# Folding the per-sample output sums into ScalarE's relu through its accumulator output, with one shared relu scratch tile and the semaphores reworked to match

A Trainium2 kernel in raw Bass, reviewed for correctness before it was run.

## The reference

~~~python
import numpy as np
import jax
import jax.numpy as jnp
def _softmax(x, axis=-1):
    return jax.nn.softmax(x, axis=axis)
def _gelu(x):
    return jax.nn.gelu(x, approximate=True)
def _silu(x):
    return jax.nn.silu(x)
def _sigmoid(x):
    return jax.nn.sigmoid(x)
def _layernorm(x, axis=-1, eps=1e-05):
    m = jnp.mean(x, axis=axis, keepdims=True)
    v = jnp.var(x, axis=axis, keepdims=True)
    return (x - m) / jnp.sqrt(v + eps)
def _scatter_add(tgt, idx, src, axis=0):
    return tgt.at[idx].add(src)
def _segment_sum(src, seg, n):
    return jax.ops.segment_sum(src, seg, n)
kernel_name = 'mk_rec_standalone_d1_rec_r8_745814'
def setup_inputs(seed: int=0):
    np.random.seed(seed)
    _w = jnp.asarray
    def _rec_inputs():
        import jax
        import jax.numpy as jnp
        _rk = jax.random.key(seed)
        r_x0 = -0.000292821 + 1.00034 * jax.random.normal(jax.random.fold_in(_rk, 1), (512, 32, 64), jnp.float32)
        return r_x0
    r_x0 = _rec_inputs()
    def _L0_rec_setup():
        import jax, jax.numpy as jnp
        import numpy as np
        B, M, D = (256, 32, 64)
        SIZES = (128, 128, 128)
        def _cin(x0, Ws, bs):
            h = x0
            outs = []
            n = len(Ws)
            for i in range(n):
                H = h.shape[1]
                Wk = Ws[i].reshape(Ws[i].shape[0], H, M)
                xk = jax.nn.relu(jnp.einsum('bhd,bmd,ohm->bod', h, x0, Wk) + bs[i][None, :, None])
                if i != n - 1:
                    half = xk.shape[1] // 2
                    outs.append(xk[:, :half])
                    h = xk[:, half:]
                else:
                    outs.append(xk)
            return jnp.concatenate([o.sum(axis=-1) for o in outs], axis=1)
        key = jax.random.key(seed)
        ks = jax.random.split(key, 7)
        x0 = jax.random.normal(ks[0], (B, M, D), dtype=jnp.float32)
        inp = {'x0': x0}
        prev = M
        for i, s in enumerate(SIZES):
            inp[f'W{i + 1}'] = jax.random.normal(ks[1 + 2 * i], (s, prev * M), dtype=jnp.float32) * 0.05
            inp[f'b{i + 1}'] = jnp.zeros((s,), dtype=jnp.float32)
            prev = s // 2 if i != len(SIZES) - 1 else s
        return inp
    _L0_rec_all = _L0_rec_setup()
    _L0_rec_in = {k: v for k, v in _L0_rec_all.items() if k in ('W1', 'b1', 'W2', 'b2', 'W3', 'b3')}
    del _L0_rec_all
    return {'r_x0': r_x0, 'L0_rec_W1': _L0_rec_in['W1'], 'L0_rec_b1': _L0_rec_in['b1'], 'L0_rec_W2': _L0_rec_in['W2'], 'L0_rec_b2': _L0_rec_in['b2'], 'L0_rec_W3': _L0_rec_in['W3'], 'L0_rec_b3': _L0_rec_in['b3']}
def reference(r_x0, L0_rec_W1, L0_rec_b1, L0_rec_W2, L0_rec_b2, L0_rec_W3, L0_rec_b3):
    import jax
    import jax.numpy as jnp
    def _L0_rec_ref(x0, W1, b1, W2, b2, W3, b3):
        import jax, jax.numpy as jnp
        import numpy as np
        B, M, D = (256, 32, 64)
        SIZES = (128, 128, 128)
        def _cin(x0, Ws, bs):
            h = x0
            outs = []
            n = len(Ws)
            for i in range(n):
                H = h.shape[1]
                Wk = Ws[i].reshape(Ws[i].shape[0], H, M)
                xk = jax.nn.relu(jnp.einsum('bhd,bmd,ohm->bod', h, x0, Wk) + bs[i][None, :, None])
                if i != n - 1:
                    half = xk.shape[1] // 2
                    outs.append(xk[:, :half])
                    h = xk[:, half:]
                else:
                    outs.append(xk)
            return jnp.concatenate([o.sum(axis=-1) for o in outs], axis=1)
        return _cin(x0, (W1, W2, W3), (b1, b2, b3))
    y = _L0_rec_ref(r_x0, L0_rec_W1, L0_rec_b1, L0_rec_W2, L0_rec_b2, L0_rec_W3, L0_rec_b3)
    return y
_drawn_inputs = setup_inputs
def setup_inputs(seed=0):
    import zlib
    import numpy as np
    out = dict(_drawn_inputs(seed))
    spreads = {'L0_rec_b1': (0.0, 0.34), 'L0_rec_b2': (0.0, 0.398), 'L0_rec_b3': (0.0, 0.358)}
    factors = {}
    for name, (base, spread) in spreads.items():
        noise = np.random.default_rng([zlib.crc32(name.encode()), seed]).standard_normal(out[name].shape)
        drawn = base * np.exp(spread * noise) if base else spread * noise
        out[name] = jnp.asarray(drawn.astype(out[name].dtype))
    for name, factor in factors.items():
        out[name] = (out[name] * factor).astype(out[name].dtype)
    return out
~~~

## The kernel before

This version passed the check below.

~~~python
import concourse.bass as bass
from concourse import mybir
from contextlib import ExitStack
import numpy as np
B, M, D = 512, 32, 64
HID, OUT = 64, 128
TOK = B * D
T = 512
BT = T // D
TILES = TOK // T
BLK = 32
NB = 128 // BLK
XC = M // NB
ROWS = 128 + XC
G = 4
Q = 4
MIXED = 2
PARTS = {1: 2, 2: 1}
HEADS = 2
WARM = 4
XSLOTS, PSLOTS, HSLOTS, LSLOTS = 4, 4, 4, 3
BANKS = 2
BLOCKS = B // 128
def x_rows():
    n = np.arange(ROWS)
    return (n % BLK + XC * (n // BLK)) % M
def shift_rows():
    p = np.arange(128)[:, None]
    return p % BLK, x_rows()[p + np.arange(XC)[None, :]]
def live(t):
    return 0 <= t < TILES
def kind(i, layer, q):
    if layer == 0:
        return "plain" if i < HEADS else "pool"
    return ("vector", "pool", "mixed" if PARTS[layer] else "plain", "pool")[q]
def parts(i, layer, q):
    k = kind(i, layer, q)
    return slice(G, G) if k == "plain" else slice(G - PARTS[layer], G) if k == "mixed" else slice(0, G)
def chunk_order(layer):
    whole = [G * MIXED + c for c in range(G - PARTS[layer])]
    return [c for c in range(G * Q) if c not in whole] + whole
ORDER = {layer: chunk_order(layer) for layer in (1, 2)}
NP = {layer: G * (Q - 1) + PARTS[layer] for layer in (1, 2)}
def spread_by_act(t):
    return t == 0
GROUPS = [(i, layer, q) for i in range(TILES + 2) for layer in range(3) if live(i - layer)
          for q in range(Q if layer else 1)]
def numbered(*kinds):
    return {g: n for n, g in enumerate(g for g in GROUPS if kind(*g) in kinds)}
POOL_NO, VECTOR_NO, PLAIN_NO = numbered("pool", "mixed"), numbered("vector"), numbered("plain", "mixed")
SPLIT_NO, SLOT_NO = numbered("pool", "vector", "mixed"), numbered("pool", "plain", "mixed")
SPLITS, SLOTTED = list(SPLIT_NO), list(SLOT_NO)
LAYER_NO = {u: n for n, u in enumerate((i, layer) for i in range(TILES + 2) for layer in range(3) if live(i - layer))}
LAYERS = list(LAYER_NO)
USE_NO = {u: n for n, u in enumerate((i, layer, lay) for i in range(TILES + 2) for layer in range(3) if live(i - layer)
                                     for lay in range(2 if layer else 1))}
USES = list(USE_NO)
def cin_kernel(nc, xrows, xdup, w1, w1t, w2, w3, bias, ident_in, out):
    f32, f32r = mybir.dt.float32, mybir.dt.float32r
    ALU, ACT, AX = mybir.AluOpType, mybir.ActivationFunctionType, mybir.AxisListType
    ctx = ExitStack()
    with ctx:
        def sb(name, shape, dt=f32):
            return ctx.enter_context(nc.sbuf_tensor(name, shape, dt))
        def ps(name, shape):
            return ctx.enter_context(nc.psum_tensor(name, shape, f32))
        def sem(name):
            return ctx.enter_context(nc.semaphore(name))
        W5 = sb("W5", [128, OUT])
        W1H, W1L = sb("W1H", [128, G, OUT], f32r), sb("W1L", [128, G, OUT], f32r)
        WF = {n: sb(f"WF{n}", [128, G * Q - NP[n], OUT]) for n in (1, 2)}
        WH = {n: sb(f"WH{n}", [128, NP[n], OUT], f32r) for n in (1, 2)}
        WL = {n: sb(f"WL{n}", [128, NP[n], OUT], f32r) for n in (1, 2)}
        bias_sb = sb("bias_sb", [128, 3])
        ident = sb("ident", [128, 128])
        X = sb("X", [128, XSLOTS, XC, T])
        XD = sb("XD", [128, T])
        H = [sb("H2", [128, 2, T]), sb("H3", [128, 2, T])]
        ZN = sb("ZN", [128, T])
        ZS = sb("ZS", [128, PSLOTS, G, T])
        ZH = sb("ZH", [128, HSLOTS, G, T], f32r)
        ZL = sb("ZL", [128, LSLOTS, G, T], f32r)
        R12 = sb("R12", [128, T])
        R3 = sb("R3", [128, T])
        S12 = sb("S12", [128, B + BT])
        S3 = sb("S3", [128, B])
        W1 = X[:, 2, 0, :].rearrange("p (g o) -> p g o", g=G)
        W1T = X[:, 2, 1, :].rearrange("p (g o) -> p g o", g=G)
        staged = X[:, 3, :, :].rearrange("p j (g o) -> p (j g) o", g=G)
        WS = {1: staged[:, 0:NP[1], :], 2: staged[:, NP[1]:NP[1] + NP[2], :]}
        OUTS = X[:, 0, 0:2, :].rearrange("p a (b c) -> p (a b) c", b=2)
        ACC = [ps(f"ACC{n}", [128, T]) for n in range(BANKS)]
        HP = [ps(f"HP{n}", [128, T]) for n in range(BANKS)]
        ZP = ps("ZP", [128, G, T])
        TR = [ZP[:, n, :] for n in range(BLOCKS)]
        w1_loaded, w5_loaded = sem("w1_loaded"), sem("w5_loaded")
        ws_loaded = [sem("ws_loaded2"), sem("ws_loaded3")]
        wf_loaded = [sem("wf_loaded2"), sem("wf_loaded3")]
        bias_loaded, ident_loaded = sem("bias_loaded"), sem("ident_loaded")
        w1_summed, w1_high, w1_low = sem("w1_summed"), sem("w1_high"), sem("w1_low")
        w_high, w_low = sem("w_high"), sem("w_low")
        cleared, blank = sem("cleared"), sem("blank")
        x_head = [sem(f"x_head{n}") for n in range(HEADS)]
        x_loaded = [sem(f"x_loaded{n}") for n in range(XSLOTS)]
        xd_loaded = sem("xd_loaded")
        lay0_loaded = [sem("lay0_loaded2"), sem("lay0_loaded3")]
        lay1_loaded = [sem("lay1_loaded2"), sem("lay1_loaded3")]
        operand_copied = sem("operand_copied")
        narrow_ready, narrow_used = sem("narrow_ready"), sem("narrow_used")
        product_ready, vector_ready = sem("product_ready"), sem("vector_ready")
        plain_used = sem("plain_used")
        high_ready, high_used = sem("high_ready"), sem("high_used")
        low_by_pool, low_by_dve, low_used = sem("low_by_pool"), sem("low_by_dve"), sem("low_used")
        hidden_done = [sem("hidden_done2"), sem("hidden_done3")]
        relu_done = [sem(f"relu_done{n}") for n in range(3)]
        sums12, sums3 = sem("sums12"), sem("sums3")
        tr_done, tr12_done = sem("tr_done"), sem("tr12_done")
        outs_ready, out12_ready, stored = sem("outs_ready"), sem("out12_ready"), sem("stored")
        block = ctx.enter_context(nc.Block())
        def wait_low(engine, g):
            if kind(*g) == "vector":
                engine.wait_ge(low_by_dve, VECTOR_NO[g] + 1)
            else:
                engine.wait_ge(low_by_pool, POOL_NO[g] + 1)
        def wait_relu(engine, i, layer):
            engine.wait_ge(relu_done[layer], i - layer + 1)
        def spread_hidden(engine, t, layer):
            engine.wait_ge(hidden_done[layer], t + 1)
            lay0, lay1 = H[layer][:, 0, :], H[layer][:, 1, :]
            src = HID if layer == 0 else 0
            rows = lay0[src:src + HID, :]
            engine.dma_start(lay0[HID - src:2 * HID - src, :], rows).then_inc(lay0_loaded[layer], 16)
            engine.dma_start(lay1[BLK:BLK + HID, :], rows).then_inc(lay1_loaded[layer], 16)
            engine.dma_start(lay1[0:BLK, :], rows[BLK:HID, :]).then_inc(lay1_loaded[layer], 16)
            engine.dma_start(lay1[128 - BLK:128, :], rows[0:BLK, :]).then_inc(lay1_loaded[layer], 16)
        @block.sync
        def _(sp):
            def load_x(t):
                src = bass.AP(xrows.tensor, t * ROWS * T, [[T, 128], [1, XC * T]])
                to = X[:, t % XSLOTS, :, :].rearrange("p j t -> p (j t)")
                sp.dma_start(to, src).then_inc(x_loaded[t % XSLOTS], 16)
            def load_x_half(t, half):
                src = bass.AP(xrows.tensor, (t * ROWS + G * half) * T, [[T, 128], [1, G * T]])
                to = X[:, t, G * half:G * half + G, :].rearrange("p j t -> p (j t)")
                sp.dma_start(to, src).then_inc(x_loaded[t] if half else x_head[t], 16)
            def load_xd(t):
                if t >= 1:
                    sp.wait_ge(operand_copied, USE_NO[t - 1, 0, 0] + 1)
                sp.dma_start(XD[:, :], xdup[t, :, :]).then_inc(xd_loaded, 16)
            def load_weights(w, wd):
                n = NP[w + 1]
                sp.dma_start(WS[w + 1], wd[:, 0:n, :]).then_inc(ws_loaded[w], 16)
                sp.dma_start(WF[w + 1][:, :, :], wd[:, n:G * Q, :]).then_inc(wf_loaded[w], 16)
            load_xd(0)
            load_x_half(0, 0)
            sp.dma_start(W1, w1[:, 0:G, :]).then_inc(w1_loaded, 16)
            sp.dma_start(W1T, w1t).then_inc(w1_loaded, 16)
            sp.dma_start(W5[:, :], w1[:, G, :]).then_inc(w5_loaded, 16)
            load_x_half(0, 1)
            sp.dma_start(bias_sb[:, :], bias).then_inc(bias_loaded, 16)
            load_xd(1)
            load_x_half(1, 0)
            load_weights(0, w2)
            load_x_half(1, 1)
            load_weights(1, w3)
            sp.dma_start(ident[:, :], ident_in).then_inc(ident_loaded, 16)
            for i in range(TILES + 2):
                t = i + 1
                if live(t) and t >= HEADS:
                    load_xd(t)
                    if t == 2:
                        sp.wait_ge(w1_low, 1)
                        sp.wait_ge(plain_used, HEADS)
                    if t == 3:
                        sp.wait_ge(w_low, 2)
                    if t >= XSLOTS:
                        sp.wait_ge(product_ready, SLOT_NO[t - XSLOTS + 2, 2, Q - 1] + 1)
                    load_x(t)
                if live(i) and not spread_by_act(i):
                    spread_hidden(sp, i, 0)
                if live(i - 1) and not spread_by_act(i - 1):
                    spread_hidden(sp, i - 1, 1)
            for n in range(BLOCKS - 1):
                sp.wait_ge(outs_ready, n + 1)
                sp.dma_start(out[128 * n:128 * n + 128, :], OUTS[:, n, :]).then_inc(stored, 16)
            last = BLOCKS - 1
            sp.wait_ge(out12_ready, 1)
            sp.dma_start(out[128 * last:B, 0:OUT], OUTS[:, last, 0:OUT]).then_inc(stored, 16)
            sp.wait_ge(outs_ready, BLOCKS)
            sp.dma_start(out[128 * last:B, OUT:2 * OUT], OUTS[:, last, OUT:2 * OUT]).then_inc(stored, 16)
            sp.wait_ge(stored, 16 * (BLOCKS + 1))
        @block.vector
        def _(dve):
            nc.vector.memset(S12[HID:2 * HID, 0:BT], 0.0).then_inc(cleared, 1)
            nc.vector.memset(S12[0:HID, B:B + BT], 0.0).then_inc(cleared, 1)
            def sum_w1():
                dve.wait_ge(w1_loaded, 32)
                w = W1[:, 1:G, :]
                nc.vector.tensor_tensor(w, w, W1T[:, 1:G, :], ALU.add).then_inc(w1_summed, 1)
            def low_w1():
                dve.wait_ge(w1_high, 1)
                nc.vector.tensor_tensor(W1L[:, :, :], W1, W1H[:, :, :], ALU.subtract).then_inc(w1_low, 1)
            def low_weights(w):
                dve.wait_ge(w_high, w + 1)
                nc.vector.tensor_tensor(WL[w + 1][:, :, :], WS[w + 1], WH[w + 1][:, :, :], ALU.subtract).then_inc(w_low, 1)
            def product(i, layer, q):
                g = i, layer, q
                t, u = i - layer, USE_NO[i, layer, q // 2]
                dve.wait_ge(operand_copied, u + 1)
                if layer == 0:
                    if i < HEADS:
                        dve.wait_ge(x_head[i], 16)
                    else:
                        dve.wait_ge(x_loaded[i % XSLOTS], 16 * (i // XSLOTS + 1))
                p, c = HP[u % BANKS][:, :].ap
                h = bass.AP(HP[u % BANKS][:, :].tensor, HP[u % BANKS][:, :].offset, [list(p), [0, G], list(c)])
                x = X[:, t % XSLOTS, G * (q % 2):G * (q % 2) + G, :]
                if kind(*g) == "vector":
                    if VECTOR_NO[g] >= 1:
                        dve.wait_ge(low_by_dve, VECTOR_NO[g])
                    nc.vector.tensor_tensor(ZP[:, :, :], h, x, ALU.mult).then_inc(vector_ready, 1)
                    return
                m = SLOT_NO[g]
                if m >= PSLOTS:
                    before = SLOTTED[m - PSLOTS]
                    if kind(*before) != "pool":
                        dve.wait_ge(plain_used, PLAIN_NO[before] + 1)
                    if kind(*before) != "plain":
                        dve.wait_ge(low_by_pool, POOL_NO[before] + 1)
                nc.vector.tensor_tensor(ZS[:, m % PSLOTS, :, :], h, x, ALU.mult).then_inc(product_ready, 1)
            def narrow(i):
                u = USE_NO[i, 0, 0]
                if i < HEADS:
                    dve.wait_ge(x_loaded[i], 16)
                if i >= 1:
                    dve.wait_ge(narrow_used, i)
                nc.vector.tensor_tensor(ZN[:, :], HP[u % BANKS][:, :], X[:, i % XSLOTS, G, :],
                                        ALU.mult).then_inc(narrow_ready, 1)
            def low(i, layer, q):
                n = SPLIT_NO[i, layer, q]
                if n >= LSLOTS:
                    dve.wait_ge(low_used, n - LSLOTS + 1)
                dve.wait_ge(high_ready, n + 1)
                nc.vector.tensor_tensor(ZL[:, n % LSLOTS, :, :], ZP[:, :, :], ZH[:, n % HSLOTS, :, :],
                                        ALU.subtract).then_inc(low_by_dve, 1)
            def sum12(i):
                lo, hi = (0 if live(i) else HID), (2 * HID if live(i - 1) else HID)
                if live(i):
                    dve.wait_ge(relu_done[0], i + 1)
                if live(i - 1):
                    dve.wait_ge(relu_done[1], i)
                nc.vector.reduce_sum(S12[lo:hi, BT * i:BT * i + BT],
                                     R12[lo:hi, :].rearrange("p (b d) -> p b d", d=D), AX.X).then_inc(sums12, 1)
            def sum3(t):
                dve.wait_ge(relu_done[2], t + 1)
                nc.vector.reduce_sum(S3[:, BT * t:BT * t + BT],
                                     R3[:, :].rearrange("p (b d) -> p b d", d=D), AX.X).then_inc(sums3, 1)
            def gather12(n):
                if n < BLOCKS - 1:
                    dve.wait_ge(tr_done, n + 1)
                else:
                    dve.wait_ge(tr12_done, BLOCKS)
                tr, o = TR[n], OUTS[:, n, :]
                nc.vector.tensor_copy(o[:, 0:HID], tr[:, 0:HID])
                last = nc.vector.tensor_copy(o[:, HID:2 * HID], tr[:, OUT + HID:2 * OUT])
                if n == BLOCKS - 1:
                    last.then_inc(out12_ready, 1)
            def gather3(n):
                dve.wait_ge(tr_done, n + 1)
                nc.vector.tensor_copy(OUTS[:, n, OUT:2 * OUT], TR[n][:, 2 * OUT:3 * OUT]).then_inc(outs_ready, 1)
            for i in range(TILES + 3):
                if live(i):
                    product(i, 0, 0)
                    if i == 0:
                        sum_w1()
                    narrow(i)
                if i == 1:
                    low_w1()
                if i == 2:
                    low_weights(1)
                if live(i - 1):
                    product(i, 1, 0)
                    if i == 1:
                        low_weights(0)
                    product(i, 1, 1)
                    if i == 1:
                        low(i, 1, 0)
                    product(i, 1, 2)
                if 0 <= i - 1 <= TILES:
                    sum12(i - 1)
                if live(i - 1):
                    if i > 1:
                        low(i, 1, 0)
                    product(i, 1, 3)
                if live(i - 2):
                    product(i, 2, 0)
                    product(i, 2, 1)
                    product(i, 2, 2)
                    if live(i - 3):
                        sum3(i - 3)
                    low(i, 2, 0)
                    product(i, 2, 3)
            for n in range(BLOCKS - 1):
                gather12(n)
                gather3(n)
            gather12(BLOCKS - 1)
            sum3(TILES - 1)
            gather3(BLOCKS - 1)
        @block.gpsimd
        def _(pool):
            nc.gpsimd.memset(R3[:, :], 0.0).then_inc(blank, 1)
            for g in POOL_NO:
                n, m = SPLIT_NO[g], SLOT_NO[g]
                if n >= LSLOTS:
                    pool.wait_ge(low_used, n - LSLOTS + 1)
                pool.wait_ge(high_ready, n + 1)
                c = parts(*g)
                nc.gpsimd.tensor_tensor(ZL[:, n % LSLOTS, c, :], ZS[:, m % PSLOTS, c, :], ZH[:, n % HSLOTS, c, :],
                                        ALU.subtract).then_inc(low_by_pool, 1)
        @block.scalar
        def _(act):
            def wait_use(u):
                i, layer, lay = USES[u]
                if layer == 0:
                    act.wait_ge(narrow_ready, i + 1)
                else:
                    act.wait_ge(product_ready, SLOT_NO[i, layer, 2 * lay + 1] + 1)
            def copy_operand(i, layer, lay):
                u, t = USE_NO[i, layer, lay], i - layer
                if layer == 0:
                    act.wait_ge(xd_loaded, 16 * (t + 1))
                    src = XD[:, :]
                else:
                    if lay == 0:
                        act.wait_ge(lay0_loaded[layer - 1], 16 * (t + 1))
                    else:
                        act.wait_ge(lay1_loaded[layer - 1], 48 * (t + 1))
                    src = H[layer - 1][:, lay, :]
                if u >= BANKS:
                    wait_use(u - BANKS)
                nc.scalar.activation(HP[u % BANKS][:, :], src, ACT.Copy).then_inc(operand_copied, 1)
            def high(i, layer, q):
                g = i, layer, q
                if kind(*g) == "plain":
                    return
                n = SPLIT_NO[g]
                if n >= HSLOTS:
                    act.wait_ge(high_used, n - HSLOTS + 1)
                    wait_low(act, SPLITS[n - HSLOTS])
                c = parts(*g)
                if kind(*g) == "vector":
                    act.wait_ge(vector_ready, VECTOR_NO[g] + 1)
                    src = ZP[:, c, :]
                else:
                    act.wait_ge(product_ready, SLOT_NO[g] + 1)
                    src = ZS[:, SLOT_NO[g] % PSLOTS, c, :]
                nc.scalar.activation(ZH[:, n % HSLOTS, c, :], src, ACT.Copy).then_inc(high_ready, 1)
            def relu(t, layer):
                acc = ACC[LAYER_NO[t + layer, layer] % BANKS]
                if layer == 0 and t < HEADS:
                    act.wait_ge(narrow_used, t + 1)
                else:
                    act.wait_ge(low_used, SPLIT_NO[t + layer, layer, Q - 1 if layer else 0] + 1)
                b = bias_sb[:, layer:layer + 1]
                if layer == 2:
                    if t >= 1:
                        act.wait_ge(sums3, t)
                    nc.scalar.activation(R3[:, :], acc[:, :], ACT.Relu, bias=b).then_inc(relu_done[2], 1)
                    return
                hid, rest = (slice(HID, 2 * HID), slice(0, HID))[::1 if layer == 0 else -1]
                if t >= 1:
                    act.wait_ge(operand_copied, USE_NO[t + layer, layer + 1, 1] + 1)
                nc.scalar.activation(H[layer][hid, 0, :], acc[hid, :], ACT.Relu,
                                     bias=b[hid, :]).then_inc(hidden_done[layer], 1)
                if spread_by_act(t):
                    spread_hidden(act, t, layer)
                if t + layer >= 1:
                    act.wait_ge(sums12, t + layer)
                nc.scalar.activation(R12[rest, :], acc[rest, :], ACT.Relu,
                                     bias=b[rest, :]).then_inc(relu_done[layer], 1)
            def high_w1():
                act.wait_ge(w1_summed, 1)
                nc.scalar.activation(W1H[:, :, :], W1, ACT.Copy).then_inc(w1_high, 1)
            def high_weights(w):
                act.wait_ge(ws_loaded[w], 16)
                nc.scalar.activation(WH[w + 1][:, :, :], WS[w + 1], ACT.Copy).then_inc(w_high, 1)
            copy_operand(0, 0, 0)
            for i in range(TILES + 2):
                if live(i - 1):
                    copy_operand(i, 1, 1)
                if live(i):
                    high(i, 0, 0)
                if live(i - 2):
                    relu(i - 2, 1)
                if live(i - 1):
                    high(i, 1, 0)
                if live(i - 2):
                    copy_operand(i, 2, 0)
                if live(i - 1):
                    high(i, 1, 1)
                if i == TILES + 1:
                    copy_operand(i, 2, 1)
                    high(i, 2, 0)
                if live(i - 3):
                    relu(i - 3, 2)
                if live(i - 1):
                    high(i, 1, 2)
                if live(i - 2) and i <= TILES:
                    copy_operand(i, 2, 1)
                if live(i - 1):
                    high(i, 1, 3)
                if i == 0:
                    high_w1()
                    act.wait_ge(bias_loaded, 16)
                    copy_operand(1, 0, 0)
                if live(i):
                    relu(i, 0)
                if live(i - 2) and i <= TILES:
                    high(i, 2, 0)
                if live(i + 1) and i >= 1:
                    copy_operand(i + 1, 0, 0)
                if live(i - 2):
                    high(i, 2, 1)
                if live(i):
                    copy_operand(i + 1, 1, 0)
                if i < 2:
                    high_weights(i)
                if live(i - 2):
                    high(i, 2, 2)
                    high(i, 2, 3)
            relu(TILES - 1, 2)
        @block.tensor
        def _(pe):
            def wait_bank(i, layer):
                n = LAYER_NO[i, layer]
                if n >= BANKS:
                    wait_relu(pe, *LAYERS[n - BANKS])
                return ACC[n % BANKS][:, :]
            def plain(g, acc, w, chunks, first):
                pe.wait_ge(product_ready, SLOT_NO[g] + 1)
                m = SLOT_NO[g]
                for n, c in enumerate(chunks):
                    last = nc.tensor.matmul(acc, w[:, n, :], ZS[:, m % PSLOTS, c, :], start=(first and n == 0), stop=False)
                last.then_inc(plain_used, 1)
            def split_high(g, acc, wh, wl, first):
                n, chunks = SPLIT_NO[g], range(G)[parts(*g)]
                pe.wait_ge(high_ready, n + 1)
                for k, c in enumerate(chunks):
                    nc.tensor.matmul(acc, wl[:, k, :], ZH[:, n % HSLOTS, c, :], start=(first and k == 0), stop=False)
                for k, c in enumerate(chunks):
                    last = nc.tensor.matmul(acc, wh[:, k, :], ZH[:, n % HSLOTS, c, :], start=False, stop=False)
                last.then_inc(high_used, 1)
            def split_low(g, acc, wh, end):
                n, chunks = SPLIT_NO[g], range(G)[parts(*g)]
                wait_low(pe, g)
                for k, c in enumerate(chunks):
                    last = nc.tensor.matmul(acc, wh[:, k, :], ZL[:, n % LSLOTS, c, :],
                                            start=False, stop=(end and k == len(chunks) - 1))
                last.then_inc(low_used, 1)
            def narrow(i, acc, end):
                pe.wait_ge(narrow_ready, i + 1)
                nc.tensor.matmul(acc, W5[:, :], ZN[:, :], start=False, stop=end).then_inc(narrow_used, 1)
            def layer1(i):
                g, acc = (i, 0, 0), wait_bank(i, 0)
                if i == 0:
                    pe.wait_ge(w1_summed, 1)
                    pe.wait_ge(w5_loaded, 16)
                if i == HEADS:
                    pe.wait_ge(w1_low, 1)
                if kind(*g) == "plain":
                    plain(g, acc, W1, range(G), True)
                    narrow(i, acc, True)
                else:
                    split_high(g, acc, W1H, W1L, True)
                    narrow(i, acc, False)
                    split_low(g, acc, W1H, True)
            def group(i, layer, q, acc):
                g = i, layer, q
                if kind(*g) in ("plain", "mixed"):
                    plain(g, acc, WF[layer], range(parts(*g).start), False)
                if kind(*g) != "plain":
                    k = ORDER[layer].index(G * q + parts(*g).start)
                    wh, wl = WH[layer][:, k:k + G, :], WL[layer][:, k:k + G, :]
                    split_high(g, acc, wh, wl, q == 0)
                    split_low(g, acc, wh, q == Q - 1)
            def turn12(n):
                a = 128 * n
                nc.tensor.transpose(TR[n][:, 0:OUT], S12[:, a:a + 128], ident[:, :])
                nc.tensor.transpose(TR[n][:, OUT:2 * OUT], S12[:, a + BT:a + BT + 128],
                                    ident[:, :]).then_inc(tr12_done, 1)
            def turn3(n):
                a = 128 * n
                nc.tensor.transpose(TR[n][:, 2 * OUT:3 * OUT], S3[:, a:a + 128], ident[:, :]).then_inc(tr_done, 1)
            def keep_warm(acc, count):
                for _ in range(count):
                    nc.tensor.matmul(acc, R3[:, 0:OUT], R3[:, :], start=True, stop=True)
            pe.wait_ge(blank, 1)
            keep_warm(ACC[0][:, :], WARM)
            for i in range(TILES + 2):
                if live(i):
                    layer1(i)
                for layer in (1, 2):
                    if not live(i - layer):
                        continue
                    acc = wait_bank(i, layer)
                    if i == 1:
                        keep_warm(acc, WARM)
                    if i == layer:
                        pe.wait_ge(wf_loaded[layer - 1], 16)
                        pe.wait_ge(w_low, layer)
                    for q in range(Q):
                        if i == TILES + 1 and q == Q - 1:
                            pe.wait_ge(cleared, 2)
                            pe.wait_ge(ident_loaded, 16)
                            pe.wait_ge(sums12, TILES + 1)
                            pe.wait_ge(sums3, 128 * (BLOCKS - 1) // BT)
                            for n in range(BLOCKS - 1):
                                turn12(n)
                                turn3(n)
                            turn12(BLOCKS - 1)
                        group(i, layer, q, acc)
            pe.wait_ge(sums3, TILES)
            turn3(BLOCKS - 1)
def kernel(**inputs):
    import concourse.bacc as bacc
    from concourse.bass_utils import run_bass_kernel_spmd
    f = {k: np.asarray(v) for k, v in inputs.items()}
    hrow, xrow = shift_rows()
    x = f["r_x0"].reshape(TILES, BT, M, D).transpose(0, 2, 1, 3).reshape(TILES, M, T)
    xdup = np.concatenate([x] * NB, axis=1)
    w = f["L0_rec_W1"].reshape(OUT, M, M)
    w1 = w[:, hrow, xrow[:, :G + 1]].transpose(1, 2, 0)
    w1t = w[:, xrow[:, :G], hrow].transpose(1, 2, 0)
    upper_first = np.r_[HID:OUT, 0:HID]
    def arranged(w, order, chunks):
        w = w.reshape(OUT, HID, M)[order]
        half = (np.arange(128) // BLK)[:, None] % 2
        lays = [w[:, BLK * ((half + lay) % 2) + hrow, xrow] for lay in (0, 1)]
        return np.concatenate(lays, axis=2).transpose(1, 2, 0)[:, chunks]
    arrays = {
        "xrows": x[:, x_rows()], "xdup": xdup, "w1": w1, "w1t": w1t,
        "w2": arranged(f["L0_rec_W2"], upper_first, ORDER[1]),
        "w3": arranged(f["L0_rec_W3"], np.arange(OUT), ORDER[2]),
        "bias": np.stack([f["L0_rec_b1"], f["L0_rec_b2"][upper_first], f["L0_rec_b3"]], axis=1),
        "ident": np.eye(128, dtype=x.dtype),
    }
    arrays = {"in_" + k: np.ascontiguousarray(v) for k, v in arrays.items()}
    nc = bacc.Bacc("TRN2", target_bir_lowering=False, num_devices=1)
    args = [nc.dram_tensor(k, v.shape, mybir.dt.from_np(v.dtype), kind="ExternalInput").ap() for k, v in arrays.items()]
    args.append(nc.dram_tensor("out", (B, 2 * OUT), mybir.dt.float32, kind="ExternalOutput").ap())
    cin_kernel(nc, *args)
    return run_bass_kernel_spmd(nc, [arrays], core_ids=[0]).results[0]["out"]
~~~

## The change

The change takes the `sum12` and `sum3` reductions off VectorE. ScalarE now runs each relu whose output is summed as eight 64-column activations, and `accum_out` writes each sample's sum straight into `S12` or `S3`. The full relu outputs are no longer needed, so `R12` and `R3` merge into one scratch tile `R`, which also feeds the TensorE warm-up matmuls. `relu_done` takes over from `sums12` and `sums3`, and a wait on `out12_ready` keeps the last transpose behind the copy out of its PSUM bank.

~~~diff
--- before.py
+++ after.py
@@ -79,10 +79,9 @@
         ZN = sb("ZN", [128, T])
         ZS = sb("ZS", [128, PSLOTS, G, T])
         ZH = sb("ZH", [128, HSLOTS, G, T], f32r)
         ZL = sb("ZL", [128, LSLOTS, G, T], f32r)
-        R12 = sb("R12", [128, T])
-        R3 = sb("R3", [128, T])
+        R = sb("R", [128, T])
         S12 = sb("S12", [128, B + BT])
         S3 = sb("S3", [128, B])
         W1 = X[:, 2, 0, :].rearrange("p (g o) -> p g o", g=G)
         W1T = X[:, 2, 1, :].rearrange("p (g o) -> p g o", g=G)
@@ -112,9 +111,8 @@
         high_ready, high_used = sem("high_ready"), sem("high_used")
         low_by_pool, low_by_dve, low_used = sem("low_by_pool"), sem("low_by_dve"), sem("low_used")
         hidden_done = [sem("hidden_done2"), sem("hidden_done3")]
         relu_done = [sem(f"relu_done{n}") for n in range(3)]
-        sums12, sums3 = sem("sums12"), sem("sums3")
         tr_done, tr12_done = sem("tr_done"), sem("tr12_done")
         outs_ready, out12_ready, stored = sem("outs_ready"), sem("out12_ready"), sem("stored")
         block = ctx.enter_context(nc.Block())
         def wait_low(engine, g):
@@ -242,20 +240,8 @@
                     dve.wait_ge(low_used, n - LSLOTS + 1)
                 dve.wait_ge(high_ready, n + 1)
                 nc.vector.tensor_tensor(ZL[:, n % LSLOTS, :, :], ZP[:, :, :], ZH[:, n % HSLOTS, :, :],
                                         ALU.subtract).then_inc(low_by_dve, 1)
-            def sum12(i):
-                lo, hi = (0 if live(i) else HID), (2 * HID if live(i - 1) else HID)
-                if live(i):
-                    dve.wait_ge(relu_done[0], i + 1)
-                if live(i - 1):
-                    dve.wait_ge(relu_done[1], i)
-                nc.vector.reduce_sum(S12[lo:hi, BT * i:BT * i + BT],
-                                     R12[lo:hi, :].rearrange("p (b d) -> p b d", d=D), AX.X).then_inc(sums12, 1)
-            def sum3(t):
-                dve.wait_ge(relu_done[2], t + 1)
-                nc.vector.reduce_sum(S3[:, BT * t:BT * t + BT],
-                                     R3[:, :].rearrange("p (b d) -> p b d", d=D), AX.X).then_inc(sums3, 1)
             def gather12(n):
                 if n < BLOCKS - 1:
                     dve.wait_ge(tr_done, n + 1)
                 else:
@@ -285,31 +271,26 @@
                     product(i, 1, 1)
                     if i == 1:
                         low(i, 1, 0)
                     product(i, 1, 2)
-                if 0 <= i - 1 <= TILES:
-                    sum12(i - 1)
                 if live(i - 1):
                     if i > 1:
                         low(i, 1, 0)
                     product(i, 1, 3)
                 if live(i - 2):
                     product(i, 2, 0)
                     product(i, 2, 1)
                     product(i, 2, 2)
-                    if live(i - 3):
-                        sum3(i - 3)
                     low(i, 2, 0)
                     product(i, 2, 3)
             for n in range(BLOCKS - 1):
                 gather12(n)
                 gather3(n)
             gather12(BLOCKS - 1)
-            sum3(TILES - 1)
             gather3(BLOCKS - 1)
         @block.gpsimd
         def _(pool):
-            nc.gpsimd.memset(R3[:, :], 0.0).then_inc(blank, 1)
+            nc.gpsimd.memset(R[:, :], 0.0).then_inc(blank, 1)
             for g in POOL_NO:
                 n, m = SPLIT_NO[g], SLOT_NO[g]
                 if n >= LSLOTS:
                     pool.wait_ge(low_used, n - LSLOTS + 1)
@@ -354,31 +335,32 @@
                 else:
                     act.wait_ge(product_ready, SLOT_NO[g] + 1)
                     src = ZS[:, SLOT_NO[g] % PSLOTS, c, :]
                 nc.scalar.activation(ZH[:, n % HSLOTS, c, :], src, ACT.Copy).then_inc(high_ready, 1)
+            def relu_sums(acc, rows, b, to, t, done):
+                for n in range(BT):
+                    d = slice(D * n, D * n + D)
+                    last = nc.scalar.activation(R[rows, d], acc[rows, d], ACT.Relu, bias=b[rows, :],
+                                                accum_out=to[rows, BT * t + n:BT * t + n + 1])
+                last.then_inc(done, 1)
             def relu(t, layer):
                 acc = ACC[LAYER_NO[t + layer, layer] % BANKS]
                 if layer == 0 and t < HEADS:
                     act.wait_ge(narrow_used, t + 1)
                 else:
                     act.wait_ge(low_used, SPLIT_NO[t + layer, layer, Q - 1 if layer else 0] + 1)
                 b = bias_sb[:, layer:layer + 1]
                 if layer == 2:
-                    if t >= 1:
-                        act.wait_ge(sums3, t)
-                    nc.scalar.activation(R3[:, :], acc[:, :], ACT.Relu, bias=b).then_inc(relu_done[2], 1)
+                    relu_sums(acc, slice(0, 2 * HID), b, S3, t, relu_done[2])
                     return
                 hid, rest = (slice(HID, 2 * HID), slice(0, HID))[::1 if layer == 0 else -1]
                 if t >= 1:
                     act.wait_ge(operand_copied, USE_NO[t + layer, layer + 1, 1] + 1)
                 nc.scalar.activation(H[layer][hid, 0, :], acc[hid, :], ACT.Relu,
                                      bias=b[hid, :]).then_inc(hidden_done[layer], 1)
                 if spread_by_act(t):
                     spread_hidden(act, t, layer)
-                if t + layer >= 1:
-                    act.wait_ge(sums12, t + layer)
-                nc.scalar.activation(R12[rest, :], acc[rest, :], ACT.Relu,
-                                     bias=b[rest, :]).then_inc(relu_done[layer], 1)
+                relu_sums(acc, rest, b, S12, t + layer, relu_done[layer])
             def high_w1():
                 act.wait_ge(w1_summed, 1)
                 nc.scalar.activation(W1H[:, :, :], W1, ACT.Copy).then_inc(w1_high, 1)
             def high_weights(w):
@@ -492,9 +474,9 @@
                 a = 128 * n
                 nc.tensor.transpose(TR[n][:, 2 * OUT:3 * OUT], S3[:, a:a + 128], ident[:, :]).then_inc(tr_done, 1)
             def keep_warm(acc, count):
                 for _ in range(count):
-                    nc.tensor.matmul(acc, R3[:, 0:OUT], R3[:, :], start=True, stop=True)
+                    nc.tensor.matmul(acc, R[:, 0:OUT], R[:, :], start=True, stop=True)
             pe.wait_ge(blank, 1)
             keep_warm(ACC[0][:, :], WARM)
             for i in range(TILES + 2):
                 if live(i):
@@ -511,16 +493,18 @@
                     for q in range(Q):
                         if i == TILES + 1 and q == Q - 1:
                             pe.wait_ge(cleared, 2)
                             pe.wait_ge(ident_loaded, 16)
-                            pe.wait_ge(sums12, TILES + 1)
-                            pe.wait_ge(sums3, 128 * (BLOCKS - 1) // BT)
+                            pe.wait_ge(relu_done[0], TILES)
+                            pe.wait_ge(relu_done[1], TILES)
+                            pe.wait_ge(relu_done[2], 128 * (BLOCKS - 1) // BT)
                             for n in range(BLOCKS - 1):
                                 turn12(n)
                                 turn3(n)
                             turn12(BLOCKS - 1)
                         group(i, layer, q, acc)
-            pe.wait_ge(sums3, TILES)
+            pe.wait_ge(relu_done[2], TILES)
+            pe.wait_ge(out12_ready, 1)
             turn3(BLOCKS - 1)
 def kernel(**inputs):
     import concourse.bacc as bacc
     from concourse.bass_utils import run_bass_kernel_spmd
~~~

## The check

The check is the build for the chip, then a run in the instruction-level simulator with its race detector on. The run must end, and the outputs must be finite and agree with the reference within bounds. The ways it can end:

A. it passes
B. a data race: two accesses to the same memory (SBUF, PSUM or DRAM) that nothing orders, a PSUM bank conflict among them
C. a semaphore race: a wait that different increments can meet, or an increment or clear that is not ordered with a wait and can change what the wait sees
D. deadlock or hang: instructions wait on each other for ever, whether the build finds the cycle, the simulator stops, or the run times out
E. NaN or inf turns up in an output or on the way
F. wrong values: finite, but they differ from the reference by more than the check allows
G. a read of memory that was never written or still holds another tile's data, or an access out of bounds
H. the build refuses the kernel: no space, an operand or instruction that the hardware rules do not allow, or a check of the builder such as low-precision accumulation
I. the chip stops the program with an error

## The review, before the run

**`R`, the merged scratch tile (least trusted).** Its writers are the Pool memset and every `relu_sums`. Its reader is `keep_warm`, which takes `R[:, 0:OUT]` as weights and `R[:, :]` as moving data. It is called before the loop and again under `if i == 1`.

The early accesses are ordered. The memset reaches PE through `pe.wait_ge(blank, 1)`. The first warm-up precedes the matmul that raises `narrow_used` to 1, and `relu(0, 0)` waits for that value before it writes `R[0:64]`. The second warm-up follows `wait_bank(1, 1)`. `LAYER_NO` is 2 there, so PE waits for `relu_done[0] >= 1`, and the writes of `relu(0, 0)` have landed.

The next writer is `relu(1, 0)`. Since t = 1 < HEADS, it waits for `narrow_used >= 2`. PE raises that in `layer1(1)`, before the second `keep_warm`, so this wait does not cover the warm-up reads. The other ScalarE waits in trip 1 up to that point are:
- `copy_operand(1, 1, 1)` waits for the lay1 DMAs and `narrow_ready >= 2`.
- `high(1, 1, 0..3)` has split numbers 0 to 3. All are below HSLOTS = 4, so `high_used` and `wait_low` are skipped. Only `vector_ready >= 1` and `product_ready >= 3, 4, 5` remain.
- The product in slot 4 makes VectorE wait for `plain_used >= 1`, which comes from `layer1(0)`.
- `operand_copied >= 4` is ScalarE's own count.
- The removed `sums12` wait would not have helped, because VectorE did not wait for the warm-up either.

PE's first increment after the second warm-up is `high_used` = 1, from group (1, 1, 0). Nothing on the path to `relu(1, 0)` waits for it. Its eight writes to `R[0:64, d]` are therefore unordered with four matmuls that read all 128 partitions of `R`.

The old code kept the warm-up on `R3`, first written after the memset by `relu(0, 2)`. That call waits on `low_used` from group (2, 2, 3), well after the warm-up. Merging `R12` into the same tile moved the first dangerous write two trips earlier.

In time, the warm-up probably ends first, because ScalarE still has the weight copy and four `high` copies to run. The warm-up result is also discarded, since group (1, 1, 0) opens with `start=True`. Values would likely stay right, but a detector that follows semaphores has no edge to use.

**Repeated ScalarE writes to `R`.** These rely on one engine's program order. For example, `relu(i-3, 2)` and then `relu(i, 0)` rewrite rows 0 to 63. This is a lesser doubt.

**`S12` and `S3`.** Layer 0 fills rows 0–63, columns 0–511. Layer 1 fills rows 64–127, columns 8–519. The memsets cover the two remaining corners. PE waits for `relu_done[0]` and `relu_done[1]` at 64, and `relu_done[2]` at 48 = 384/8 columns for the first three blocks, then 64. Each `relu_done` rises once per call, on the eighth activation. Earlier activations are covered by in-order completion, as the unincremented first copy in `gather12` already was.

**ACC banks.** The last of the eight reads raises `relu_done`, and `wait_bank` uses that before reuse. Safe.

**`TR[3]`.** `turn3(3)` writes the bank that `gather12(3)` reads. `pe.wait_ge(out12_ready, 1)` orders them. The PSUM page of the Trainium skill says two engines in one bank and quadrant collide even at disjoint columns, so this wait is needed and sufficient.

**ZP reuse by the transposes.** Group q = 0 already made PE wait for `low_by_dve`, so VectorE and ScalarE are finished with ZP. Safe.

**Deadlock.** `gather12(3)` needs `tr12_done` = 4, raised before the new PE wait. `relu(63, 1)` runs early in ScalarE's trip 65 and needs only trip 64's matmuls. No cycle.

**Build and numerics.** `accum_out` is `[64, 1]` or `[128, 1]` fp32, with matching partition starts. Sums of 64 fp32 values change at most in rounding. `R` is fully initialised before any read.

Chances: A 17%, B 75%, C 1%, D 1%, E 1%, F 2%, G 1%, H 2%, I 0%.

Forecast: B

## The result

The version failed with a data race.

~~~text
RaceCondition: Single-core race (core 0)
WRITE(R) without proper synchronization with prior op READ(R) which is PE instruction #18, but this WRITE is only synchronized with PE instructions through #14.
Prior Instruction I-10029 :  PE Matmult out=[dt.float32@ACC0_set:[[512, 128], [1, 512]]] in=[dt.float32@R_set:[[512, 128], [1, 512]], dt.float32@R_set:[[512, 128], [1, 128]]] start_tensor_calc=True stop_tensor_calc=True tile_size=(128, 128) tile_position=(0, 0) 
Current Instruction I-4798 : ACT Activation out=[dt.float32@R_set:[[512, 64], [1, 64]], dt.float32@S12_set+8:[[520, 64], [1, 1]]] in=[dt.float32@ACC1_set:[[512, 64], [1, 64]], dt.float32@bias_sb_set:[[3, 64], [1, 1]], 1, 0] func=ActivationFunctionType.Relu 
~~~

## The repair

A later version passed the same check. Against the failing version:

~~~diff
--- before.py
+++ after.py
@@ -80,7 +80,7 @@
         ZS = sb("ZS", [128, PSLOTS, G, T])
         ZH = sb("ZH", [128, HSLOTS, G, T], f32r)
         ZL = sb("ZL", [128, LSLOTS, G, T], f32r)
-        R = sb("R", [128, T])
+        BLANK = sb("BLANK", [128, T])
         S12 = sb("S12", [128, B + BT])
         S3 = sb("S3", [128, B])
         W1 = X[:, 2, 0, :].rearrange("p (g o) -> p g o", g=G)
@@ -289,7 +289,7 @@
             gather3(BLOCKS - 1)
         @block.gpsimd
         def _(pool):
-            nc.gpsimd.memset(R[:, :], 0.0).then_inc(blank, 1)
+            nc.gpsimd.memset(BLANK[:, :], 0.0).then_inc(blank, 1)
             for g in POOL_NO:
                 n, m = SPLIT_NO[g], SLOT_NO[g]
                 if n >= LSLOTS:
@@ -339,7 +339,7 @@
             def relu_sums(acc, rows, b, to, t, done):
                 for n in range(BT):
                     d = slice(D * n, D * n + D)
-                    last = nc.scalar.activation(R[rows, d], acc[rows, d], ACT.Relu, bias=b[rows, :],
+                    last = nc.scalar.activation(acc[rows, d], acc[rows, d], ACT.Relu, bias=b[rows, :],
                                                 accum_out=to[rows, BT * t + n:BT * t + n + 1])
                 last.then_inc(done, 1)
             def relu(t, layer):
@@ -475,7 +475,7 @@
                 nc.tensor.transpose(TR[n][:, 2 * OUT:3 * OUT], S3[:, a:a + 128], ident[:, :]).then_inc(tr_done, 1)
             def keep_warm(acc, count):
                 for _ in range(count):
-                    nc.tensor.matmul(acc, R[:, 0:OUT], R[:, :], start=True, stop=True)
+                    nc.tensor.matmul(acc, BLANK[:, 0:OUT], BLANK[:, :], start=True, stop=True)
             pe.wait_ge(blank, 1)
             keep_warm(ACC[0][:, :], WARM)
             for i in range(TILES + 2):
~~~

## Which parts matter

Each of these was run through the same check:

- only the part of the repair at lines 342 to 342 (from `last = nc.scalar.activation(R[rows, d], acc[rows, d], ACT.Relu, bias=b`) of the failing version: passed the check

## Why

**The fault.** The change merged two tiles with different jobs into `R`. PE reads it as warm-up data through `nc.tensor.matmul(acc, R[:, 0:OUT], R[:, :], start=True, stop=True)`. ScalarE writes it as relu scratch through `nc.scalar.activation(R[rows, d], acc[rows, d], ...)`. The warm-up runs twice, and no semaphore orders the second run before the second layer-0 relu.

**Who the message names.** The ScalarE instruction reads `ACC1_set` on 64 partitions and writes `S12_set+8`.
- In `relu(1, 0)`, `LAYER_NO[1, 0]` is 1, so the bank is ACC1.
- Its rows are 0 to 63, and the sum column for n = 0 is BT * 1 + 0 = 8.
- So it is the first of the eight activations of `relu(1, 0)`.

The PE read writes ACC0. The second `keep_warm` uses `wait_bank(1, 1)`, whose number 2 gives bank 0.

**The two numbers.** Count PE matmuls from 1, leaving out the waits:
- first warm-up: 1 to 4
- `layer1(0)`, four plain and one narrow: 5 to 9
- `layer1(1)`: 10 to 14
- second warm-up: 15 to 18

`relu(1, 0)` takes the branch `act.wait_ge(narrow_used, t + 1)`, that is `narrow_used >= 2`, which matmul 14 raises. The four warm-up matmuls follow it and increment nothing. Hence "only synchronized with PE instructions through #14" against "PE instruction #18".

**No other path.** PE's next increment is `high_used` = 1, from group (1, 1, 0).
- ScalarE's four `high` copies before `relu(1, 0)` have split numbers 0 to 3. These are below HSLOTS = 4, so they skip the `high_used` and `wait_low` waits.
- VectorE's waits on PE up to that point are `narrow_used >= 1` in `narrow(1)` and `plain_used >= 1` for the product with `SLOT_NO` 4, both from `layer1(0)`.
- Pool's low for split number 3 does wait for `low_used`, but ScalarE does not wait for that low before `relu(1, 0)`.

The first relu is safe: its wait for `narrow_used >= 1` puts it after the first warm-up, and PE passes `wait_bank(1, 1)` only after `relu_done[0] >= 1`, so `relu(0, 0)` precedes the second warm-up. In the version before the change the warm-up read `R3`. Its first relu write, `relu(0, 2)`, waits on `low_used` from group (2, 2, 3).

**The repair.** The line that counts replaces `R[rows, d]` by `acc[rows, d]` as the activation's output. The run with that part alone passed. Afterwards only the Pool memset writes `R`, and `blank` orders it before both warm-ups.

This cures the race, because the conflicting write is gone rather than hidden. The writes moved to PSUM under waits that already guarded the reads. The relu waits for the finished accumulation. PE reuses the bank only after `wait_bank` sees `relu_done`, raised on the eighth activation. Each 64-column slice is read and rewritten by one activation, and nothing reads it afterwards before a `start=True` matmul.

The three other edits only rename `R` to `BLANK`. They change no order.

**Not settled.** The failing run stopped at its first race, so it does not show whether later writes to the shared scratch would also be reported. Keeping a warm-up tile apart from a relu scratch tile would remove this pair of accesses (not run), and a wait for `high_used >= 1` before `relu(1, 0)` would order it (not run). Both leave the repeated ScalarE writes to the scratch, which the repaired version does not contain.

## On a chip

Reading the code, wrong output would not be expected from this race on a chip. The warm-up result is discarded, because group (1, 1, 0) opens on the same bank with `start=True` over all 128 partitions and 512 columns, and nothing else reads the relu values in `R`. This rests on the code and on the Trainium skill's "PSUM — Partial Sum Buffer", which says a matmul that carries the first-in-group flag overwrites; no chip run is shown.

## The review in hindsight

The review was right, and named the same pair of accesses as the tool. What decided it was listing both warm-up calls and asking what ScalarE had waited for before each following write to `R`. The step was: "PE raises that in `layer1(1)`, before the second `keep_warm`, so this wait does not cover the warm-up reads." It then closed the indirect routes with numbers: split numbers 0 to 3 against HSLOTS, and `plain_used >= 1` from `layer1(0)`.

It also cleared `relu(0, 0)` correctly through `narrow_used` and `wait_bank(1, 1)`, instead of calling every early write to `R` a race.

The passing run agrees with its findings on `S12`, `S3`, `TR[3]`, deadlock and build, since that code is unchanged there; it does not test the claim that the `out12_ready` wait is needed. Its lesser doubt about repeated ScalarE writes to `R` is not answered: the repair removes those writes, and the failing run stopped at the first activation of `relu(1, 0)`, the first of them, naming only PE's read. Its argument that the warm-up probably ends first in time fits the message, which calls PE's read the prior operation, but no chip run shown tests it.

## What to carry to other kernels

When two tiles are merged into one, list every reader and writer of both, including warm-up or dummy instructions whose results are thrown away, and check each new pair. A wait covers a producer at most up to the instruction that raised the awaited value; work issued after it with no increment of its own stays uncovered until a later increment is awaited. Discarded values do not excuse the access: the race detector goes by order.
